# Adaptive layer-norm block with windowed top-k attention and routed expert mixing

A Trainium2 kernel in raw Bass, and a series of changes to it. Each change is traced through the code, then its result is given.

A prologue normalises and projects all of `x` into `hT_all` and `qT_all`, while small routing computations, which run on into the first steps, prepare per-batch gates and expert matrices. The main loop, `steps`, then handles 64 chunks of 128 rows as a software pipeline: at step `i` the engines together work on chunks from `i + 3` (row norms) down to `i - 3` (second modulation, expert matmul and output). PE does distances, transposes and matmuls into PSUM banks, ACT evacuates them and evaluates activations, DVE does the selection rounds, gpsimd does elementwise products, and sync moves rows and results by DMA. Buffers have one, two or four slots picked by `ph`. Counting semaphores order the engines: a wait for `k + 1` means chunk `k` is ready, and a lower count guards the reuse of a slot.

## The kernel

This version passes the check below. Parts that the changes do not touch are left out, as marked.

~~~python
from contextlib import ExitStack
import numpy as np
import concourse.bass as bass
from concourse import mybir
ALU = mybir.AluOpType
ACT = mybir.ActivationFunctionType
F32 = mybir.dt.float32
BF16 = mybir.dt.bfloat16
AX_X = mybir.AxisListType.X
P = 128
NB, T, D = 8, 1024, 128
NH, HD = 8, 16
WIN, TOPK = 64, 32
RANK = 4
NE, ER = 8, 64
NR, NG = 4, 2
TP = T + WIN
CH = P
NCH = NB * T // CH
CPB = T // CH
HALF = 512
VD = HD + 1
SW = 3 * WIN + 2 * HD
BIG = 1e30
GONE = -1e4
EPS_LN = 1e-5
GATE2 = 0.2 * 0.2
C_ID = 0
C_MASK = C_ID + P
C_UNF = C_MASK + SW
C_ROW = C_UNF + 2 * WIN
C_SELN = C_ROW + 3
C_SELQ = C_SELN + NG * NH
C_SELE = C_SELQ + NR * HD
C_BLK = C_SELE + HD
C_EXP = C_BLK + NG * NR
C_END = C_EXP + NE * ER
# ... lines 38 to 65 left out
def adaln_block(nc, x, encq, encv, w1, b1, w2, b2, base, hebu, hebv, dec, wr, amat, bmat, cin, wmod, consts, out):
    ctx = ExitStack()
    def sb(name, shape, dt=F32):
        return ctx.enter_context(nc.sbuf_tensor(name, shape, dt))
    def sem(name):
        return ctx.enter_context(nc.semaphore(name))
    with ctx:
# ... lines 73 to 166 left out
        psD = ctx.enter_context(nc.psum_tensor("psD", [P, 4, 512], F32))
        psW = ctx.enter_context(nc.psum_tensor("psW", [P, 2, 512], F32))
        psC = ctx.enter_context(nc.psum_tensor("psC", [P, 512], F32))
        psX = ctx.enter_context(nc.psum_tensor("psX", [P, 512], F32))
# ... lines 171 to 173 left out
        pC = psC[:, 0:NH * 2 * VD]
        pO = psX[:, 2 * P:3 * P]
        pAtt = psX[:, 3 * P:4 * P]
        pN2 = psX[:, 0:P]
        pY = psX[:, P:2 * P]
        pN = psW[0:NH, 0, 0:3 * WIN]
        pNN = psW[:, 0, 3 * WIN:3 * WIN + NH]
        con_in = sem("con_in")
        c_in = sem("c_in")
        wq_in = sem("wq_in")
        wts_in = sem("wts_in")
        bias_set = sem("bias_set")
        bf_set = sem("bf_set")
# ... lines 187 to 248 left out
        wt_ready = sem("wt_ready")
        wts_ready = sem("wts_ready")
        c_ready = sem("c_ready")
        cst_ready = sem("cst_ready")
        den_done = sem("den_done")
        rden_ready = sem("rden_ready")
        sq_ready = sem("sq_ready")
        nm_done = sem("nm_done")
        nb_done = sem("nb_done")
        rs_done = sem("rs_done")
        n2_ready = sem("n2_ready")
        n2g_ready = sem("n2g_ready")
        lnn_done = sem("lnn_done")
        rnn_ready = sem("rnn_ready")
        mix_step = sem("mix_step")
        osp_ready = sem("osp_ready")
        po_ready = sem("po_ready")
# ... lines 266 to 278 left out
        def need(eng, s, value):
            if isinstance(value, int) and value <= 0:
                return
            eng.wait_ge(s, value)
        def wait_alone(eng, s, value):
            if isinstance(value, int) and value <= 0:
                return
            eng.wait_ge(s, value)
            if not isinstance(value, int):
                eng.sem_inc(waits_alone, 1)
        ROWS_IN = 16 * (1 + NR + NG + NR)
        FIRST, LAST = -3, NCH + 2
        LOOP0, LOOP1, UNROLL = 5, 58, 4
        def steps(eng, step, routing=None):
            for i in range(FIRST, LOOP0):
                if routing and i <= 1:
                    routing(i)
                step(i, i % UNROLL)
            with eng.Fori(LOOP0, LOOP1, UNROLL) as i0:
                for u in range(UNROLL):
                    step(i0 + u, (LOOP0 + u) % UNROLL)
            for i in range(LOOP1 + UNROLL - 1, LAST + 1):
                step(i, i % UNROLL)
        def there(i, off):
            return not isinstance(i, int) or 0 <= i + off < NCH
        def column(k):
            return k * CH + (k // CPB) * WIN
        block = ctx.enter_context(nc.Block())
        @block.sync
        def _(sync):
            xh = x.rearrange("(n c p) d -> p n c d", c=4, p=P)
            for n in range(2):
                sync.dma_start(xp[:, n], xh[:, n]).then_inc(xp_in[n], 16)
            sync.dma_start(c_sb[:], cin).then_inc(c_in, 16)
            sync.dma_start(wmod_sb[:], wmod).then_inc(c_in, 16)
            sync.dma_start(con[:], consts).then_inc(con_in, 16)
            sync.dma_start(encq_sb[:], encq).then_inc(wq_in, 16)
            for dst, src in ((encv_sb, encv), (w1_sb, w1), (b1_sb, b1), (w2_sb, w2), (b2_sb, b2), (base_sb, base),
                             (hebu_sb, hebu), (hebv_sb, hebv), (dec_sb, dec), (wr_sb, wr), (a_sb, amat), (b_sb, bmat)):
                sync.dma_start(dst[:], src).then_inc(wts_in, 16)
            sync.dma_start(x0_sb[:], x.rearrange("(b t) d -> b t d", b=NB)[:, 0, :]).then_inc(wts_in, 16)
            for n in range(2, 4):
                sync.dma_start(xp[:, n], xh[:, n]).then_inc(xp_in[n], 16)
            with sync.Fori(4, 2 * NB - 3, 4) as n0:
                for u in range(4):
                    sync.wait_ge(xn_ready, n0 - 3 + u)
                    sync.dma_start(xp[:, u], xh[:, bass.ds(n0 + u, 1)].squeeze(1)).then_inc(xp_in[u], 16)
            xc = x.rearrange("(n p) d -> p n d", p=P)
            oc = out.rearrange("(n p) d -> p n d", p=P)
            def step(i, ph):
                k = i - 3
                if there(i, -3):
                    s = (ph - 3) % 2
                    sync.wait_ge(yo_ready, k + 1)
                    sync.dma_start(oc[:, bass.ds(k, 1)].squeeze(1), yo[:, s]).then_inc(out_in[s], 16)
                k, s = i + 3, (ph + 3) % 2
                if there(i, 3):
                    c0 = column(k)
                    need(sync, dist_ready, k - 1)
                    sync.dma_start(hst[:, s], hT_all[:, bass.ds(c0, 3 * WIN)]).then_inc(rows_in[s], 16)
                    for r in range(NR):
                        rows = slice(32 * r, 32 * r + HD + 1)
                        sync.dma_start(tst[rows, s, r], qT_all[rows, :, bass.ds(c0 + WIN, CH)]).then_inc(rows_in[s], 16)
                    sync.wait_ge(nst_ready, k + 1)
                    for g in range(NG):
                        sync.dma_start(sst[HD:P:32, s, g, 0:3 * WIN], nst[g:NH:NG, s]).then_inc(rows_in[s], 16)
                    for r in range(NR):
                        sync.dma_start(tst[32 * r + HD + 1:32 * r + HD + 2, s, r], nst[NG * r:NG * (r + 1), s, WIN:3 * WIN]).then_inc(rows_in[s], 16)
                k = i + 1
                if there(i, 1):
                    need(sync, att_ready, k - 3)
                    sync.dma_start(xs[:, (ph + 1) % 4], xc[:, bass.ds(k, 1)].squeeze(1)).then_inc(xs_in[(ph + 1) % 4], 16)
            sync.wait_ge(pads_ready, 2 * NB)
            sync.wait_ge(q_ready, 4 * NB)
            sync.wait_ge(hT_ready, 2 * NB)
            sync.wait_ge(ones_set, 7)
            steps(sync, step)
            for s in range(2):
                sync.wait_ge(out_in[s], 16 * NCH // 2)
        @block.gpsimd
        def _(pool):
            links = [0]
            def link(ins):
                links[0] += 1
                ins.then_inc(pool_chain, 1)
                pool.wait_ge(pool_chain, links[0])
            for col, value in enumerate((EPS_LN, 1e-8, 1.0, 0.0)):
                nc.gpsimd.memset(bias[:, col:col + 1], value).then_inc(bias_set, 1)
            nc.gpsimd.memset(udiag[:], 0.0).then_inc(ones_set, 1)
            for s in range(4):
                nc.gpsimd.memset(vst[:, s, :, :, HD:VD], 1.0).then_inc(ones_set, 1)
            nc.gpsimd.memset(tst[:], 0.0).then_inc(ones_set, 1)
            pool.wait_ge(con_in, 16)
            nc.gpsimd.tensor_copy(sst[:, :, :, 3 * WIN:3 * WIN + HD].rearrange("p s g e -> p (s g) e"),
                                  con[:, C_SELE:C_SELE + HD].unsqueeze(1).broadcast_to([P, 2 * NG, HD])).then_inc(ones_set, 1)
            nc.gpsimd.tensor_copy(ident_bf[:], ident).then_inc(bf_set, 1)
            nc.gpsimd.tensor_copy(mask_bf[:], con[:, C_MASK:C_MASK + SW]).then_inc(bf_set, 1)
            pool.wait_ge(wts_in, 16 * 13)
            pool.wait_ge(ones_set, 1)
            hk = NH * RANK
            for g in range(NG):
# ... lines 380 to 383 left out
            with pool.Fori(0, NB) as b:
                c0 = b * TP
                pool.wait_ge(hT_ready, 2 * b + 1)
                nc.gpsimd.tensor_copy(hT_all[:, bass.ds(c0, WIN)],
                                      hT_all[:, bass.ds(c0 + WIN, 1)].broadcast_to([P, WIN])).then_inc(pads_ready, 1)
                pool.wait_ge(q_ready, 4 * b + 2)
                nc.gpsimd.tensor_copy(qT_all[:, :, bass.ds(c0, WIN)],
                                      qT_all[:, :, bass.ds(c0 + WIN, 1)].broadcast_to([P, NG, WIN])).then_inc(pads_ready, 1)
            pool.wait_ge(aS_ready, 1)
            pool.wait_ge(pads_ready, 2 * NB)
            pool.wait_ge(q_ready, 4 * NB)
            def step(i, ph):
                k, s, s4 = i - 2, ph % 2, (ph - 2) % 4
                if there(i, -2):
                    q, hb = qh[:, s4, :, 0:HD], qh[:, s4, :, HD:2 * HD]
                    h3 = "p (h e) -> p h e"
                    pool.wait_ge(rnn_ready, k + 1)
                    nc.gpsimd.tensor_tensor(hsc[:], gat[:, s4], rnn[:, s], ALU.mult).then_inc(mix_step, 1)
                    pool.wait_ge(mix_step, 4 * k + 1)
                    nc.gpsimd.tensor_tensor(t2[:].rearrange(h3, h=NH), hb, hsc[:].unsqueeze(2).broadcast_to([P, NH, HD]),
                                            ALU.mult).then_inc(mix_step, 1)
                    pool.wait_ge(rden_ready, k + 1)
                    nc.gpsimd.tensor_tensor(t1[:].rearrange(h3, h=NH), cst[:, s, :, 0:HD],
                                            rden[:, s].unsqueeze(2).broadcast_to([P, NH, HD]), ALU.mult).then_inc(mix_step, 1)
                    pool.wait_ge(mix_step, 4 * k + 3)
                    nc.gpsimd.tensor_tensor(t1[:], t1[:], t2[:], ALU.add).then_inc(mix_step, 1)
                    pool.wait_ge(mix_step, 4 * k + 4)
                    need(pool, po_ready, k - 1)
                    nc.gpsimd.tensor_tensor(osp[:, s].rearrange(h3, h=NH), t1[:].rearrange(h3, h=NH), q,
                                            ALU.mult).then_inc(osp_ready, 1)
                k, s, s4 = i - 1, (ph - 1) % 2, (ph - 1) % 4
                if there(i, -1):
                    need(pool, wt_ready, 8 * (k - 1))
                    for w in range(2):
                        pool.wait_ge(wsel_ready, 2 * k + 1 + w)
                        heads = slice(4 * w, 4 * w + 4)
                        nc.gpsimd.tensor_tensor(
# ... lines 421 to 424 left out
                if there(i, 3):
                    b, c0 = k // CPB, column(k)
                    wait_alone(pool, dist_ready, k - 1)
                    nc.gpsimd.tensor_tensor(sst[:, s, :, 0:3 * WIN], qT_all[:, :, bass.ds(c0, 3 * WIN)],
                                            aS[:, :, bass.ds(b, 1)].broadcast_to([P, NG, 3 * WIN]), ALU.mult).then_inc(s_ready, 1)
                    wait_alone(pool, pn_ready, k - 1)
                    nc.gpsimd.tensor_tensor(selm[:, s], seln, aS[:, :, bass.ds(b, 1)].broadcast_to([P, NG, NH]),
                                            ALU.mult).then_inc(opnd_ready, 1)
                k, s4 = i + 1, (ph + 1) % 4
                if there(i, 1):
                    wait_alone(pool, n2_ready, k + 1)
                    wait_alone(pool, rnn_ready, k - 3)
                    nc.gpsimd.tensor_scalar(gat[:, s4], n2[:, s4], GATE2, 0.1, ALU.is_gt, ALU.mult).then_inc(n2g_ready, 1)
                    nc.gpsimd.tensor_scalar(n2g[:, s4], n2[:, s4], 1e-18, None, ALU.max).then_inc(n2g_ready, 1)
            def routing(i):
                if i == 0:
                    pool.wait_ge(r0_dve, 10)
                    for kt in range(2, 4):
                        nc.gpsimd.tensor_tensor(bsc[:, kt], b_sb[:, kt].unsqueeze(1).broadcast_to([P, NB, D]),
                                                gate_er[:, kt].unsqueeze(2).broadcast_to([P, NB, D]), ALU.mult).then_inc(bsc_ready, 1)
                if i == 1:
                    pool.wait_ge(pG_ready, 2)
            steps(pool, step, routing)
        @block.scalar
        def _(act):
            act.preload_act_table_set("natural_log_exp_and_others")
            act.wait_ge(c_in, 32)
            nc.scalar.activation(ec[:], c_sb[:], ACT.Exp, scale=-1.0).then_inc(ec_ready, 1)
            act.wait_ge(pmod_ready, 1)
            nc.scalar.activation(modT[:].rearrange("p j b -> p (j b)"), psC[:, 0:6 * NB], ACT.Copy).then_inc(modT_ready, 1)
            act.wait_ge(pmod_ready, 2)
            for j in range(2):
                nc.scalar.activation(modn[:, j * 384:(j + 1) * 384], psW[0:NB, j, 0:384], ACT.Copy).then_inc(modn_ready, 1)
            act.wait_ge(bias_set, 4)
            act.wait_ge(modT_ready, 2)
            act.wait_ge(con_in, 16)
            def invstd(n, u):
                act.wait_ge(mv_ready, 4 * n + 4)
                nc.scalar.activation(rs_p[:, u], mv_p[:, u, :, 1], ACT.Ln, bias=bias[:, 0:1]).then_inc(lnv_p, 1)
                act.wait_ge(lnv_p, n + 1)
                nc.scalar.activation(rs_p[:, u], rs_p[:, u], ACT.Exp, scale=-0.5).then_inc(rs_ready, 1)
            def columns(n):
                return bass.ds((n // 2) * TP + WIN + (n % 2) * HALF, HALF)
            def to_hT(n, u):
                b = n // 2
                act.wait_ge(pT_ready, n + 1)
                nc.scalar.activation(hT_all[:, columns(n)], psW[:, u % 2], ACT.Identity, bias=modT[:, 0, bass.ds(b, 1)],
                                     scale=modT[:, 1, bass.ds(b, 1)]).then_inc(hT_ready, 1)
            def to_q(n, u):
                for g in range(NG):
                    act.wait_ge(pq_ready, 2 * n + g + 1)
                    nc.scalar.activation(qT_all[:, g, columns(n)], psD[:, 2 * (u % 2) + g], ACT.Relu,
                                         bias=con[:, C_ROW + 2:C_ROW + 3],
                                         accum_out=qsum[:, g, u % 2, bass.ds(n // 2, 1)]).then_inc(q_ready, 1)
            invstd(0, 0)
            invstd(1, 1)
# ... lines 481 to 493 left out
            for g in range(NG):
                nc.scalar.activation(selheb[:, g, 1], psX[:, 256 + g * 64:320 + g * 64], ACT.Copy).then_inc(selheb_ready, 1)
            for s in range(2):
                nc.scalar.activation(sst[:, s, :, 3 * WIN + HD:SW], psX[:, 384:384 + NG * HD].rearrange("p (g e) -> p g e", g=NG),
                                     ACT.Copy).then_inc(selheb_ready, 1)
            act.wait_ge(pm1_ready, 1)
            nc.scalar.activation(h1[:], psX[0:64, 0:NB], ACT.Gelu, bias=b1_sb[:]).then_inc(h1_ready, 1)
            act.preload_act_table_set("natural_log_exp_and_others")
            act.wait_ge(p0_ready, 1)
            nc.scalar.activation(z8[:, 0:2].rearrange("p a b -> p (a b)"), psW[0:NB, 1, 0:256], ACT.Copy).then_inc(r0_act, 1)
            nc.scalar.activation(z8[:, 2], psW[0:NB, 1, 256:384], ACT.Relu).then_inc(r0_act, 1)
            act.wait_ge(r0_dve, 1)
            nc.scalar.activation(s8[:, 2], s8[:, 1], ACT.Ln).then_inc(r0_act, 1)
            act.wait_ge(r0_act, 3)
            nc.scalar.activation(s8[:, 3], s8[:, 2], ACT.Exp, scale=-0.5).then_inc(r0_act, 1)
            act.wait_ge(z_ready, 1)
            nc.scalar.activation(sp[:, 1], sp[:, 0], ACT.Abs).then_inc(sp_act, 1)
            act.wait_ge(sp_act, 1)
            nc.scalar.activation(sp[:, 2], sp[:, 1], ACT.Exp, scale=-1.0).then_inc(sp_act, 1)
            act.wait_ge(sp_dve, 1)
            nc.scalar.activation(sp[:, 4], sp[:, 3], ACT.Ln).then_inc(sp_act, 1)
            def routing(i):
                if i == -3:
                    act.wait_ge(r0_dve, 4)
                    nc.scalar.activation(s8[:, 7, 0:1], s8[:, 6, 1:2], ACT.Ln, bias=bias[0:NB, 0:1]).then_inc(r0_act, 1)
                    act.wait_ge(r0_act, 5)
                    nc.scalar.activation(s8[:, 7, 1:2], s8[:, 7, 0:1], ACT.Exp, scale=-0.5).then_inc(r0_act, 1)
                if i == -2:
                    act.wait_ge(r0_dve, 7)
                    nc.scalar.activation(s8[:, 11], s8[:, 8], ACT.Exp, bias=s8[:, 10, 0:1]).then_inc(r0_act, 1)
            def step(i, ph):
                k, s, s4 = i - 1, (ph - 1) % 2, (ph - 1) % 4
                if there(i, -1):
                    for w in range(2):
                        wk = work[:, s, w * 4 * WIN:(w + 1) * 4 * WIN]
                        act.wait_ge(picked, 16 * k + 15 + w)
                        nc.scalar.activation(wk, wk, ACT.Square).then_inc(square_done, 1)
                        act.wait_ge(square_done, 2 * k + 1 + w)
                        nc.scalar.activation(wk, wk, ACT.Exp, scale=-1.0).then_inc(wsel_ready, 1)
                k, s = i + 3, (ph + 3) % 2
                if there(i, 3):
                    need(act, pn_ready, k - 1)
                    nc.scalar.activation(sqs[:, s], qT_all[:, :, bass.ds(column(k), 3 * WIN)], ACT.Square).then_inc(sq_ready, 1)
                k, s, s4 = i + 1, (ph + 1) % 2, (ph + 1) % 4
                if there(i, 1):
                    act.wait_ge(dist_ready, k + 1)
                    need(act, picked, 16 * (k - 2) + 4)
                    e = key[:, s].rearrange("p (h j) -> p h j", h=NH)
                    nc.scalar.activation(e[0:WIN], pH[0:WIN, :, 0:WIN], ACT.Relu).then_inc(outer_ready, 1)
                if there(i, -2):
                    act.wait_ge(po_ready, i - 1)
                    nc.scalar.activation(oT[:, ph % 2], pO, ACT.Copy).then_inc(oT_ready, 1)
                if there(i, 1):
                    nc.scalar.activation(e[WIN:P], pH[WIN:P, :, 2 * WIN:3 * WIN], ACT.Relu).then_inc(outer_ready, 1)
                def to_wts(w):
                    if there(i, -1):
                        act.wait_ge(wt_ready, 8 * (i - 1) + 4 * w + 4)
                        need(act, c_ready, i - 2)
                        nc.scalar.activation(wts[:, (ph - 1) % 2, 4 * w:4 * w + 4].rearrange("p h t -> p (h t)"), psW[:, w],
                                             ACT.Copy).then_inc(wts_ready, 1)
                to_wts(0)
                if there(i, -2):
                    act.wait_ge(att_ready, i - 1)
                    nc.scalar.activation(x2[:, ph % 2], pAtt, ACT.Copy).then_inc(x2_ready, 1)
                k, s, s4 = i + 1, (ph + 1) % 2, (ph + 1) % 4
                if there(i, 1):
                    need(act, osp_ready, k - 3)
                    nc.scalar.activation(qh[:, s4], pQH, ACT.Copy).then_inc(qhs_ready, 1)
                to_wts(1)
                k, s = i - 3, (ph - 3) % 2
                if there(i, -3):
                    b = k // CPB
                    act.wait_ge(pn2_ready, k + 1)
                    need(act, y_ready, k - 1)
                    nc.scalar.activation(h2T[:, s], pN2, ACT.Identity, bias=modT[:, 3, bass.ds(b, 1)],
                                         scale=modT[:, 4, bass.ds(b, 1)]).then_inc(h2T_ready, 1)
                k, s = i + 1, (ph + 1) % 2
                if there(i, 1):
                    act.wait_ge(d2_ready, k + 1)
                    nc.scalar.activation(key[:, s], key[:, s], ACT.Ln, bias=bias[:, 1:2]).then_inc(ln_done, 1)
                    act.wait_ge(ln_done, k + 1)
                    nc.scalar.activation(key[:, s], key[:, s], ACT.Exp, scale=0.25).then_inc(key_ready, 1)
                k, s = i - 1, (ph - 1) % 2
                if there(i, -1):
                    act.wait_ge(c_ready, k + 1)
                    need(act, osp_ready, k - 1)
                    pc = pC.rearrange("p (h v e) -> p h v e", h=NH, v=2)
                    nc.scalar.activation(cst[0:WIN, s], pc[0:WIN, :, 0], ACT.Copy).then_inc(cst_ready, 1)
                    nc.scalar.activation(cst[WIN:P, s], pc[WIN:P, :, 1], ACT.Copy).then_inc(cst_ready, 1)
                k, s = i - 3, (ph - 3) % 2
                if there(i, -3):
                    act.wait_ge(y_ready, k + 1)
                    need(act, out_in[s], 16 * (k // 2))
                    nc.scalar.activation(yo[:, s], pY, ACT.Copy).then_inc(yo_ready, 1)
                k, s, s4 = i - 1, (ph - 1) % 2, (ph - 1) % 4
                if there(i, -1):
                    act.wait_ge(n2g_ready, 2 * (k + 1))
                    nc.scalar.activation(lnn[:], n2g[:, s4], ACT.Ln).then_inc(lnn_done, 1)
                    act.wait_ge(lnn_done, k + 1)
                    nc.scalar.activation(rnn[:, s], lnn[:], ACT.Exp, scale=-0.5).then_inc(rnn_ready, 1)
                k, s = i - 2, ph % 2
                if there(i, -2):
                    act.wait_ge(mvc_ready, k + 1)
                    nc.scalar.activation(lv_c[:], mv_c[:, s, 1:2], ACT.Ln, bias=bias[:, 0:1]).then_inc(lnc_done, 1)
                    nc.scalar.activation(nm_c[:], mv_c[:, s, 0:1], ACT.Copy, scale=-1.0).then_inc(nm_done, 1)
                k3, s3 = i + 3, (ph + 3) % 2
                if there(i, 3):
                    act.wait_ge(pn_ready, k3 + 1)
                    need(act, n2g_ready, 2 * (k3 - 3))
                    nc.scalar.activation(n2[:, (ph + 3) % 4], pNN, ACT.Copy, scale=-2.0).then_inc(n2_ready, 1)
                if there(i, -2):
                    act.wait_ge(lnc_done, k + 1)
                    nc.scalar.activation(rs_c[:, s:s + 1], lv_c[:], ACT.Exp, scale=-0.5).then_inc(rs_done, 1)
                if there(i, 3):
                    need(act, rows_in[s3], ROWS_IN * (k3 // 2))
                    nc.scalar.activation(nst[:, s3], pN, ACT.Copy).then_inc(nst_ready, 1)
                if there(i, -2):
                    act.wait_ge(nm_done, k + 1)
                    act.wait_ge(rs_done, k + 1)
                    nc.scalar.activation(nb_c[:], nm_c[:], ACT.Identity, bias=bias[:, 3:4], scale=rs_c[:, s:s + 1]).then_inc(nb_done, 1)
                k, s4 = i + 2, (ph + 2) % 4
                if there(i, 2):
                    act.wait_ge(v_ready, k + 1)
                    need(act, c_ready, k - 3)
                    nc.scalar.activation(vst[:, s4, :, :, 0:HD], pV.rearrange("p v (h e) -> p h v e", h=NH),
                                         ACT.Relu).then_inc(vst_ready, 1)
                k, s = i - 2, ph % 2
                if there(i, -2):
                    act.wait_ge(nb_done, k + 1)
                    need(act, pn2_ready, k - 1)
                    nc.scalar.activation(n_c[:, s], x2[:, s], ACT.Identity, bias=nb_c[:], scale=rs_c[:, s:s + 1]).then_inc(nc_ready, 1)
            act.wait_ge(pads_ready, 2 * NB)
            steps(act, step, routing)
        @block.vector
        def _(dve):
            links = [0]
            def link(ins):
                links[0] += 1
                ins.then_inc(dve_chain, 1)
                dve.wait_ge(dve_chain, links[0])
# ... lines 634 to 651 left out
            for g in range(NG):
                v.tensor_copy(selheb[:, g, 0], con[:, C_SELQ:C_SELQ + NR * HD]).then_inc(selheb_ready, 1)
            def stats(n, u):
                dve.wait_ge(xp_in[u], 16 * (n // 4) + 16)
                for c in range(4):
                    v.bn_stats(st_p[:, u, c], xp[:, u, c]).then_inc(st_ready, 1)
                for c in range(4):
                    wait_alone(dve, st_ready, 4 * n + c + 1)
                    v.bn_aggr(mv_p[:, u, c], st_p[:, u, c]).then_inc(mv_ready, 1)
            def normalise(n, u):
                dve.wait_ge(rs_ready, n + 1)
                need(dve, pT_ready, n - 1)
                for c in range(4):
                    last = v.tensor_scalar(xn[:, u % 2, c], xp[:, u, c], mv_p[:, u, c, 0:1],
                                           rs_p[:, u, c:c + 1], ALU.subtract, ALU.mult)
                last.then_inc(xn_ready, 1)
            def every_8th(b):
                dve.wait_ge(q_ready, 4 * b + 4)
                v.tensor_reduce(qsum8[:, :, bass.ds(b, 1)], qT_all[:, :, bass.ds(b * TP + WIN, T // 8, step=8)],
                                AX_X, ALU.add).then_inc(qsum8_ready, 1)
# ... lines 672 to 699 left out
            def gate_weights(pr):
                dve.wait_ge(pgate_ready, pr + 1)
                two = slice(2 * pr, 2 * pr + 2)
                gate_ps = psC[:].rearrange("p (b u d) -> p b u d", b=2, u=2)
                v.tensor_tensor(dec_b[:, two], dec_sb[:].unsqueeze(1).broadcast_to([P, 2, D]), gate_ps[:, :, 0], ALU.mult)
                v.tensor_copy(g_b[:, two], gate_ps[:, :, 1]).then_inc(gatew_ready, 1)
# ... lines 706 to 742 left out
            v.tensor_scalar(aS[:].rearrange("p g b -> p (g b)"), sp[:, 7], con[:, C_ROW:C_ROW + 1],
                            con[:, C_ROW + 1:C_ROW + 2], ALU.mult, ALU.add).then_inc(aS_ready, 1)
            dve.wait_ge(r0_pe, 1)
            v.tensor_copy(o0T[:], psX[:, 128:128 + NB]).then_inc(r0_dve, 1)
            gate_weights(2)
            dve.wait_ge(r0_pe, 2)
            link(v.tensor_tensor(z8[:, 7], psX[0:NB, 256:384], gn[:, 0], ALU.mult))
            link(v.tensor_tensor(z8[:, 7], z8[:, 7], x0_sb[:], ALU.add))
            link(v.bn_stats(s8[:, 9, 0:6], z8[:, 7]))
            v.bn_aggr(s8[:, 6, 0:2], s8[:, 9, 0:6]).then_inc(r0_dve, 1)
            gate_weights(3)
            dve.wait_ge(r0_act, 6)
            v.tensor_scalar(z8[:, 8], z8[:, 7], s8[:, 6, 0:1], s8[:, 7, 1:2], ALU.subtract, ALU.mult).then_inc(r0_dve, 1)
            dve.wait_ge(r0_pe, 3)
            link(v.tensor_tensor(h0T[:], psX[:, 136:136 + NB], modT[:, 4], ALU.mult))
            v.tensor_tensor(h0T[:], h0T[:], modT[:, 3], ALU.add).then_inc(r0_dve, 1)
            def routing(i):
                if i == -1:
                    dve.wait_ge(r0_pe, 4)
                    lg = s8[:, 8]
                    link(v.tensor_copy(lg, psX[0:NB, 144:144 + NE]))
                    link(v.max(s8[:, 9], lg))
                    v.tensor_scalar(s8[:, 10, 0:1], s8[:, 9, 0:1], -1.0, None, ALU.mult).then_inc(r0_dve, 1)
                    link(v.tensor_scalar(s8[:, 12], lg, s8[:, 9, 1:2], None, ALU.is_gt))
                    link(v.tensor_scalar(s8[:, 13], lg, s8[:, 9, 1:2], None, ALU.is_equal))
                    link(v.tensor_copy(s8[:, 14], s8[:, 13]))
                    for sh in (1, 2, 4):
                        link(v.tensor_copy(s8[:, 15], s8[:, 14]))
                        link(v.tensor_tensor(s8[:, 14, sh:NE], s8[:, 14, sh:NE], s8[:, 15, 0:NE - sh], ALU.add))
                    link(v.tensor_reduce(s8[:, 16, 0:1], s8[:, 12], AX_X, ALU.add))
                    link(v.tensor_scalar(s8[:, 16, 1:2], s8[:, 16, 0:1], -1.0, 2.0, ALU.mult, ALU.add))
                    link(v.tensor_scalar(s8[:, 17], s8[:, 14], s8[:, 16, 1:2], None, ALU.is_le))
                    link(v.tensor_tensor(s8[:, 17], s8[:, 17], s8[:, 13], ALU.mult))
                    link(v.tensor_tensor(s8[:, 17], s8[:, 17], s8[:, 12], ALU.add))
                    dve.wait_ge(r0_act, 7)
                    link(v.tensor_tensor(s8[:, 18], s8[:, 11], s8[:, 17], ALU.mult))
                    link(v.tensor_reduce(s8[:, 19, 0:1], s8[:, 18], AX_X, ALU.add))
                    link(v.reciprocal(s8[:, 19, 1:2], s8[:, 19, 0:1]))
                    v.tensor_scalar(s8[:, 20], s8[:, 18], s8[:, 19, 1:2], None, ALU.mult).then_inc(r0_dve, 1)
                    dve.wait_ge(r0_pe, 5)
                    v.tensor_copy(gateT[:], psX[0:NE, 152:152 + NB]).then_inc(r0_dve, 1)
                    dve.wait_ge(r0_pe, 6)
                    v.tensor_copy(gate_er[:].rearrange("p k b -> p (k b)"), psX[:, 160:160 + 4 * NB]).then_inc(r0_dve, 1)
                    dve.wait_ge(r0_dve, 10)
                    for kt in range(2):
                        v.tensor_tensor(bsc[:, kt], b_sb[:, kt].unsqueeze(1).broadcast_to([P, NB, D]),
                                        gate_er[:, kt].unsqueeze(2).broadcast_to([P, NB, D]), ALU.mult).then_inc(bsc_ready, 1)
                if i == 1:
                    expert_matrices(0)
            def expert_matrices(half):
                four = slice(4 * half, 4 * half + 4)
                dve.wait_ge(pG_ready, half + 1)
                need(dve, gb_ready, half)
                link(v.tensor_tensor(mI[:], (psC, psX)[half][:].rearrange("p (b d) -> p b d", b=4),
                                     ident.unsqueeze(1).broadcast_to([P, 4, D]), ALU.add))
                v.tensor_tensor(g_b[:, four], g_b[:, four], mI[:], ALU.mult).then_inc(gb_ready, 1)
            def rounds(i, ph, rnd, between=None, late=None):
                s = ph % 2
# ... lines 801 to 816 left out
            def step(i, ph):
# ... lines 818 to 825 left out
                if there(i, 1):
                    dve.wait_ge(qhs_ready, k + 1)
                    e = key[:, s].rearrange("p (h j) -> p h j", h=NH)
                    v.scalar_tensor_tensor(out=e, in0=pH[:, :, WIN:2 * WIN], scalar=0.0, in1=e, op0=ALU.max, op1=ALU.min).then_inc(d2_ready, 1)
                if there(i, 0):
                    rounds(i, ph, 2)
# ... lines 832 to 844 left out
                def late():
                    if there(i, -1):
                        dve.wait_ge(den_done, i)
                        v.reciprocal(rden[:, (ph - 1) % 2], den[:, (ph - 1) % 2]).then_inc(rden_ready, 1)
# ... lines 849 to 855 left out
        def _(pe):
# ... lines 857 to 873 left out
            def to_pT(n, u):
                pe.wait_ge(xn_ready, n + 1)
                need(pe, hT_ready, n - 1)
                for c in range(4):
                    last = nc.tensor.transpose(psW[:, u % 2, c * P:(c + 1) * P], xn[:, u % 2, c], ident)
                last.then_inc(pT_ready, 1)
            def to_pq(n, u):
                pe.wait_ge(hT_ready, n + 1)
                for g in range(NG):
                    mm(psD[:, 2 * (u % 2) + g], encq_sb[:, g],
                       hT_all[:, bass.ds((n // 2) * TP + WIN + (n % 2) * HALF, HALF)],
                       start=True, stop=True).then_inc(pq_ready, 1)
# ... lines 886 to 892 left out
            for n in range(2 * NB - 3, 2 * NB):
                if n + 1 < 2 * NB:
                    to_pT(n + 1, n + 1)
                to_pq(n, n)
            def gate_rows(pr):
                pe.wait_ge(gates_n_ready, 1)
                need(pe, gatew_ready, pr)
                for j in range(2):
                    last = mm(psC[:, j * 256:(j + 1) * 256], con[0:NB, 2 * pr + j:2 * pr + j + 1].broadcast_to([NB, P]),
                              gn[:].rearrange("b u d -> b (u d)"), start=True, stop=True)
                last.then_inc(pgate_ready, 1)
# ... lines 904 to 912 left out
            for g in range(NG):
                o = psW[0:NB, 1, 0:256].rearrange("p (a r g e) -> p a r g e", a=2, r=NR, g=NG)[:, :, :, g]
                mm(o, qT_all[:, g, first], selheb[:, g].rearrange("p a (r e) -> p a r e", r=NR), start=True, stop=True)
            mm(psW[0:NB, 1, 256:384], hT_all[:, first], encv_sb[:], start=True, stop=True).then_inc(p0_ready, 1)
            pe.wait_ge(h1_ready, 1)
            for g in range(NG):
# ... lines 919 to 921 left out
            pe.wait_ge(z_ready, 1)
            pe.wait_ge(r0_dve, 2)
            nc.tensor.transpose(psX[:, 128:128 + NB], z8[:, 6], con[0:NB, 0:NB]).then_inc(r0_pe, 1)
            gate_rows(2)
            pe.wait_ge(r0_dve, 3)
            mm(psX[0:NB, 256:384], o0T[:], dec_sb[:], start=True, stop=True).then_inc(r0_pe, 1)
            gate_rows(3)
            pe.wait_ge(r0_dve, 5)
            nc.tensor.transpose(psX[:, 136:136 + NB], z8[:, 8], con[0:NB, 0:NB]).then_inc(r0_pe, 1)
            pe.wait_ge(bf_set, 2)
            pe.wait_ge(ones_set, 7)
            def routing(i):
                if i == -2:
                    pe.wait_ge(r0_dve, 6)
                    mm(psX[0:NB, 144:144 + NE], h0T[:], wr_sb[:], start=True, stop=True).then_inc(r0_pe, 1)
                if i == -1:
                    pe.wait_ge(r0_dve, 8)
                    nc.tensor.transpose(psX[0:NE, 152:152 + NB], s8[:, 20], con[0:NB, 0:NB]).then_inc(r0_pe, 1)
                    pe.wait_ge(r0_dve, 9)
                    for kt in range(4):
                        last = mm(psX[:, 160 + kt * NB:160 + (kt + 1) * NB], con[0:NE, C_EXP + kt * P:C_EXP + (kt + 1) * P],
                                  gateT[:], start=True, stop=True)
                    last.then_inc(r0_pe, 1)
                if i == 0:
                    pe.wait_ge(bsc_ready, 4)
                    pe.wait_ge(gatew_ready, NB // 2)
                    for half, bank in enumerate((psC, psX)):
                        for kt in range(4):
                            last = mm(bank[:], a_sb[:, kt], bsc[:, kt, 4 * half:4 * half + 4].rearrange("p b d -> p (b d)"),
                                      start=(kt == 0), stop=(kt == 3))
                        last.then_inc(pG_ready, 1)
            def bank_of(r):
                return psD[:, r].rearrange("p (g x) -> p g x", g=NG)
            def distances(s, r):
                mm(bank_of(r)[:, :, 0:SW], ident_bf[:], mask_bf[:].unsqueeze(1).broadcast_to([P, NG, SW]), start=True,
                   stop=False, skip_group_check=True)
                for g in range(NG):
                    last = mm(bank_of(r)[:, g, 0:SW], tst[:, s, r, g], sst[:, s, g], start=False, stop=(g == NG - 1),
                              skip_group_check=True)
                return last
            def step(i, ph):
                s = ph % 2
                if there(i, -2):
                    pe.wait_ge(osp_ready, i - 1)
                    need(pe, yo_ready, i - 3)
                    nc.tensor.transpose(pO, osp[:, s], ident).then_inc(po_ready, 1)
                def weights_T(w):
                    k, s = i - 1, (ph - 1) % 2
                    if there(i, -1):
                        pe.wait_ge(w_ready, 2 * k + 1 + w)
                        if w == 0:
                            need(pe, nst_ready, min(k + 4, NCH) if isinstance(k, int) else k + 4)
                        need(pe, wts_ready, 2 * k - 1 + w)
                        if w == 1:
                            need(pe, vst_ready, min(k + 3, NCH) if isinstance(k, int) else k + 3)
                        for h in range(4 * w, 4 * w + 4):
                            nc.tensor.transpose(psW[:, w, (h % 4) * P:(h % 4 + 1) * P], wun[:, s, h],
                                                ident).then_inc(wt_ready, 1)
                weights_T(0)
                s, x4 = ph % 2, (ph - 2) % 4
                if there(i, -2):
                    k = i - 2
                    pe.wait_ge(xs_in[x4], 16 * (k // 4) + 16)
                    pe.wait_ge(oT_ready, k + 1)
                    mm(pAtt, ident, xs[:, x4], start=True, stop=False)
                    mm(pAtt, oT[:, s], dec_b[:, bass.ds(k // CPB, 1)].squeeze(1), start=False, stop=True).then_inc(att_ready, 1)
                weights_T(1)
                k, s = i - 3, (ph - 3) % 2
                if there(i, -3):
                    pe.wait_ge(nc_ready, k + 1)
                    need(pe, x2_ready, min(k + 2, NCH) if isinstance(k, int) else k + 2)
                    nc.tensor.transpose(pN2, n_c[:, s], ident).then_inc(pn2_ready, 1)
                k, s, s4 = i - 1, (ph - 1) % 2, (ph - 1) % 4
                if there(i, -1):
                    if isinstance(i, int) and i == 1:
                        pe.wait_ge(gb_ready, 2)
                    need(pe, cst_ready, 2 * k)
                    pe.wait_ge(vst_ready, k + 1)
                    for h in range(NH):
                        if h % 4 == 0:
                            pe.wait_ge(wts_ready, 2 * k + 1 + h // 4)
                        last = mm(pC[:, h * 2 * VD:(h + 1) * 2 * VD], wts[:, s, h],
# ... lines 1004 to 1006 left out
                if there(i, -3):
                    pe.wait_ge(h2T_ready, k + 1)
                    mm(pY, ident, x2[:, s], start=True, stop=False)
                    mm(pY, h2T[:, s], g_b[:, bass.ds(k // CPB, 1)].squeeze(1), start=False, stop=True).then_inc(y_ready, 1)
                k, s = i + 3, (ph + 3) % 2
                if there(i, 3):
                    pe.wait_ge(opnd_ready, k + 1)
                    need(pe, nst_ready, k)
                    need(pe, wts_ready, 2 * (k - 3))
                    pe.wait_ge(sq_ready, k + 1)
                    for g in range(NG):
                        mm(pN, selm[:, s, g], sqs[:, s, g], start=(g == 0), stop=(g == NG - 1))
                    for g in range(NG):
                        last = mm(pNN, sqs[:, s, g, WIN:3 * WIN], seln[:, g], start=(g == 0), stop=(g == NG - 1))
                    last.then_inc(pn_ready, 1)
                k, s = i + 2, (ph + 2) % 2
                if there(i, 2):
                    pe.wait_ge(rows_in[s], ROWS_IN * (k // 2) + ROWS_IN)
                    need(pe, vst_ready, k)
                    need(pe, wts_ready, 2 * (k - 2))
# ... lines 1027 to 1034 left out
def kernel(**inputs):
# ... lines 1036 to 1038 left out
    def padded(w):
        w = w.reshape(w.shape[:-1] + (NR, NG, HD))
        w = np.moveaxis(w, -2, -3)
        w = np.pad(w, [(0, 0)] * (w.ndim - 1) + [(0, 32 - HD)])
        return w.reshape(w.shape[:-3] + (NG, P))
# ... lines 1044 to 1065 left out
    args = [nc.dram_tensor(k, v.shape, F32, kind="ExternalInput").ap() for k, v in arrays.items()]
    args.append(nc.dram_tensor("out_0", (NB * T, D), F32, kind="ExternalOutput").ap())
# ... lines 1068 to 1071 left out
~~~

## The check

Each version is built for the chip and then run in the instruction-level simulator with its race detector on. The run must end, and the outputs must be finite and agree with the reference within bounds. A version can fail by a data race (a PSUM bank conflict among them), a semaphore race, a deadlock, NaN or inf, wrong values, a read of memory that it has not written, or a refusal by the build. The simulator fills memory that was never written with NaN and refuses most reads of bytes that still belong to an earlier tile.

## Change 1, to the kernel above

This one passes the check and is taken as given; later changes start from it.

~~~diff
--- before.py
+++ after.py
@@ -252,7 +252,6 @@
         cst_ready = sem("cst_ready")
         den_done = sem("den_done")
         rden_ready = sem("rden_ready")
-        sq_ready = sem("sq_ready")
         nm_done = sem("nm_done")
         nb_done = sem("nb_done")
         rs_done = sem("rs_done")
@@ -430,6 +429,8 @@
                     wait_alone(pool, pn_ready, k - 1)
                     nc.gpsimd.tensor_tensor(selm[:, s], seln, aS[:, :, bass.ds(b, 1)].broadcast_to([P, NG, NH]),
                                             ALU.mult).then_inc(opnd_ready, 1)
+                    win = qT_all[:, :, bass.ds(c0, 3 * WIN)]
+                    nc.gpsimd.tensor_tensor(sqs[:, s], win, win, ALU.mult).then_inc(opnd_ready, 1)
                 k, s4 = i + 1, (ph + 1) % 4
                 if there(i, 1):
                     wait_alone(pool, n2_ready, k + 1)
@@ -530,21 +531,24 @@
                         nc.scalar.activation(wk, wk, ACT.Square).then_inc(square_done, 1)
                         act.wait_ge(square_done, 2 * k + 1 + w)
                         nc.scalar.activation(wk, wk, ACT.Exp, scale=-1.0).then_inc(wsel_ready, 1)
-                k, s = i + 3, (ph + 3) % 2
-                if there(i, 3):
-                    need(act, pn_ready, k - 1)
-                    nc.scalar.activation(sqs[:, s], qT_all[:, :, bass.ds(column(k), 3 * WIN)], ACT.Square).then_inc(sq_ready, 1)
+                k, s = i - 3, (ph - 3) % 2
+                if there(i, -3):
+                    act.wait_ge(nb_done, k + 1)
+                    need(act, pn2_ready, k - 1)
+                    nc.scalar.activation(n_c[:, s], x2[:, s], ACT.Identity, bias=nb_c[:], scale=rs_c[:, s:s + 1]).then_inc(nc_ready, 1)
+                if there(i, -2):
+                    act.wait_ge(po_ready, i - 1)
+                    nc.scalar.activation(oT[:, ph % 2], pO, ACT.Copy).then_inc(oT_ready, 1)
                 k, s, s4 = i + 1, (ph + 1) % 2, (ph + 1) % 4
                 if there(i, 1):
                     act.wait_ge(dist_ready, k + 1)
                     need(act, picked, 16 * (k - 2) + 4)
                     e = key[:, s].rearrange("p (h j) -> p h j", h=NH)
                     nc.scalar.activation(e[0:WIN], pH[0:WIN, :, 0:WIN], ACT.Relu).then_inc(outer_ready, 1)
+                    nc.scalar.activation(e[WIN:P], pH[WIN:P, :, 2 * WIN:3 * WIN], ACT.Relu).then_inc(outer_ready, 1)
                 if there(i, -2):
-                    act.wait_ge(po_ready, i - 1)
-                    nc.scalar.activation(oT[:, ph % 2], pO, ACT.Copy).then_inc(oT_ready, 1)
-                if there(i, 1):
-                    nc.scalar.activation(e[WIN:P], pH[WIN:P, :, 2 * WIN:3 * WIN], ACT.Relu).then_inc(outer_ready, 1)
+                    act.wait_ge(att_ready, i - 1)
+                    nc.scalar.activation(x2[:, ph % 2], pAtt, ACT.Copy).then_inc(x2_ready, 1)
                 def to_wts(w):
                     if there(i, -1):
                         act.wait_ge(wt_ready, 8 * (i - 1) + 4 * w + 4)
@@ -552,9 +556,6 @@
                         nc.scalar.activation(wts[:, (ph - 1) % 2, 4 * w:4 * w + 4].rearrange("p h t -> p (h t)"), psW[:, w],
                                              ACT.Copy).then_inc(wts_ready, 1)
                 to_wts(0)
-                if there(i, -2):
-                    act.wait_ge(att_ready, i - 1)
-                    nc.scalar.activation(x2[:, ph % 2], pAtt, ACT.Copy).then_inc(x2_ready, 1)
                 k, s, s4 = i + 1, (ph + 1) % 2, (ph + 1) % 4
                 if there(i, 1):
                     need(act, osp_ready, k - 3)
@@ -617,12 +618,6 @@
                     need(act, c_ready, k - 3)
                     nc.scalar.activation(vst[:, s4, :, :, 0:HD], pV.rearrange("p v (h e) -> p h v e", h=NH),
                                          ACT.Relu).then_inc(vst_ready, 1)
-                k, s = i - 2, ph % 2
-                if there(i, -2):
-                    act.wait_ge(nb_done, k + 1)
-                    need(act, pn2_ready, k - 1)
-                    nc.scalar.activation(n_c[:, s], x2[:, s], ACT.Identity, bias=nb_c[:], scale=rs_c[:, s:s + 1]).then_inc(nc_ready, 1)
-            act.wait_ge(pads_ready, 2 * NB)
             steps(act, step, routing)
         @block.vector
         def _(dve):
@@ -783,6 +778,7 @@
                     v.tensor_copy(gateT[:], psX[0:NE, 152:152 + NB]).then_inc(r0_dve, 1)
                     dve.wait_ge(r0_pe, 6)
                     v.tensor_copy(gate_er[:].rearrange("p k b -> p (k b)"), psX[:, 160:160 + 4 * NB]).then_inc(r0_dve, 1)
+                if i == 0:
                     dve.wait_ge(r0_dve, 10)
                     for kt in range(2):
                         v.tensor_tensor(bsc[:, kt], b_sb[:, kt].unsqueeze(1).broadcast_to([P, NB, D]),
@@ -925,13 +921,13 @@
             gate_rows(2)
             pe.wait_ge(r0_dve, 3)
             mm(psX[0:NB, 256:384], o0T[:], dec_sb[:], start=True, stop=True).then_inc(r0_pe, 1)
-            gate_rows(3)
-            pe.wait_ge(r0_dve, 5)
-            nc.tensor.transpose(psX[:, 136:136 + NB], z8[:, 8], con[0:NB, 0:NB]).then_inc(r0_pe, 1)
             pe.wait_ge(bf_set, 2)
             pe.wait_ge(ones_set, 7)
             def routing(i):
                 if i == -2:
+                    gate_rows(3)
+                    pe.wait_ge(r0_dve, 5)
+                    nc.tensor.transpose(psX[:, 136:136 + NB], z8[:, 8], con[0:NB, 0:NB]).then_inc(r0_pe, 1)
                     pe.wait_ge(r0_dve, 6)
                     mm(psX[0:NB, 144:144 + NE], h0T[:], wr_sb[:], start=True, stop=True).then_inc(r0_pe, 1)
                 if i == -1:
@@ -1010,10 +1006,9 @@
                     mm(pY, h2T[:, s], g_b[:, bass.ds(k // CPB, 1)].squeeze(1), start=False, stop=True).then_inc(y_ready, 1)
                 k, s = i + 3, (ph + 3) % 2
                 if there(i, 3):
-                    pe.wait_ge(opnd_ready, k + 1)
+                    pe.wait_ge(opnd_ready, 2 * (k + 1))
                     need(pe, nst_ready, k)
                     need(pe, wts_ready, 2 * (k - 3))
-                    pe.wait_ge(sq_ready, k + 1)
                     for g in range(NG):
                         mm(pN, selm[:, s, g], sqs[:, s, g], start=(g == 0), stop=(g == NG - 1))
                     for g in range(NG):
~~~

## Change 2, on top of change 1

~~~diff
--- before.py
+++ after.py
@@ -177,7 +177,7 @@
         pN2 = psX[:, 0:P]
         pY = psX[:, P:2 * P]
         pN = psW[0:NH, 0, 0:3 * WIN]
-        pNN = psW[:, 0, 3 * WIN:3 * WIN + NH]
+        pNN = psC[:, NH * 2 * VD:NH * 2 * VD + NH]
         con_in = sem("con_in")
         c_in = sem("c_in")
         wq_in = sem("wq_in")
@@ -255,6 +255,7 @@
         nm_done = sem("nm_done")
         nb_done = sem("nb_done")
         rs_done = sem("rs_done")
+        nn_ready = sem("nn_ready")
         n2_ready = sem("n2_ready")
         n2g_ready = sem("n2g_ready")
         lnn_done = sem("lnn_done")
@@ -430,6 +431,7 @@
                     nc.gpsimd.tensor_tensor(selm[:, s], seln, aS[:, :, bass.ds(b, 1)].broadcast_to([P, NG, NH]),
                                             ALU.mult).then_inc(opnd_ready, 1)
                     win = qT_all[:, :, bass.ds(c0, 3 * WIN)]
+                    wait_alone(pool, nn_ready, k - 1)
                     nc.gpsimd.tensor_tensor(sqs[:, s], win, win, ALU.mult).then_inc(opnd_ready, 1)
                 k, s4 = i + 1, (ph + 1) % 4
                 if there(i, 1):
@@ -546,6 +548,11 @@
                     e = key[:, s].rearrange("p (h j) -> p h j", h=NH)
                     nc.scalar.activation(e[0:WIN], pH[0:WIN, :, 0:WIN], ACT.Relu).then_inc(outer_ready, 1)
                     nc.scalar.activation(e[WIN:P], pH[WIN:P, :, 2 * WIN:3 * WIN], ACT.Relu).then_inc(outer_ready, 1)
+                k, s4 = i + 2, (ph + 2) % 4
+                if there(i, 2):
+                    act.wait_ge(nn_ready, k + 1)
+                    need(act, n2g_ready, 2 * (k - 3))
+                    nc.scalar.activation(n2[:, s4], pNN, ACT.Copy, scale=-2.0).then_inc(n2_ready, 1)
                 if there(i, -2):
                     act.wait_ge(att_ready, i - 1)
                     nc.scalar.activation(x2[:, ph % 2], pAtt, ACT.Copy).then_inc(x2_ready, 1)
@@ -598,14 +605,11 @@
                     nc.scalar.activation(lv_c[:], mv_c[:, s, 1:2], ACT.Ln, bias=bias[:, 0:1]).then_inc(lnc_done, 1)
                     nc.scalar.activation(nm_c[:], mv_c[:, s, 0:1], ACT.Copy, scale=-1.0).then_inc(nm_done, 1)
                 k3, s3 = i + 3, (ph + 3) % 2
-                if there(i, 3):
-                    act.wait_ge(pn_ready, k3 + 1)
-                    need(act, n2g_ready, 2 * (k3 - 3))
-                    nc.scalar.activation(n2[:, (ph + 3) % 4], pNN, ACT.Copy, scale=-2.0).then_inc(n2_ready, 1)
                 if there(i, -2):
                     act.wait_ge(lnc_done, k + 1)
                     nc.scalar.activation(rs_c[:, s:s + 1], lv_c[:], ACT.Exp, scale=-0.5).then_inc(rs_done, 1)
                 if there(i, 3):
+                    act.wait_ge(pn_ready, k3 + 1)
                     need(act, rows_in[s3], ROWS_IN * (k3 // 2))
                     nc.scalar.activation(nst[:, s3], pN, ACT.Copy).then_inc(nst_ready, 1)
                 if there(i, -2):
@@ -961,6 +965,15 @@
                     pe.wait_ge(osp_ready, i - 1)
                     need(pe, yo_ready, i - 3)
                     nc.tensor.transpose(pO, osp[:, s], ident).then_inc(po_ready, 1)
+                k, s = i + 2, (ph + 2) % 2
+                if there(i, 2):
+                    need(pe, n2_ready, k)
+                    need(pe, cst_ready, 2 * (k - 3))
+                    if isinstance(i, int) and i in (0, 1):
+                        pe.wait_ge(gb_ready, 1 + i)
+                    for g in range(NG):
+                        last = mm(pNN, sqs[:, s, g, WIN:3 * WIN], seln[:, g], start=(g == 0), stop=(g == NG - 1))
+                    last.then_inc(nn_ready, 1)
                 def weights_T(w):
                     k, s = i - 1, (ph - 1) % 2
                     if there(i, -1):
@@ -989,8 +1002,7 @@
                     nc.tensor.transpose(pN2, n_c[:, s], ident).then_inc(pn2_ready, 1)
                 k, s, s4 = i - 1, (ph - 1) % 2, (ph - 1) % 4
                 if there(i, -1):
-                    if isinstance(i, int) and i == 1:
-                        pe.wait_ge(gb_ready, 2)
+                    need(pe, n2_ready, min(k + 4, NCH) if isinstance(k, int) else k + 4)
                     need(pe, cst_ready, 2 * k)
                     pe.wait_ge(vst_ready, k + 1)
                     for h in range(NH):
@@ -1010,9 +1022,7 @@
                     need(pe, nst_ready, k)
                     need(pe, wts_ready, 2 * (k - 3))
                     for g in range(NG):
-                        mm(pN, selm[:, s, g], sqs[:, s, g], start=(g == 0), stop=(g == NG - 1))
-                    for g in range(NG):
-                        last = mm(pNN, sqs[:, s, g, WIN:3 * WIN], seln[:, g], start=(g == 0), stop=(g == NG - 1))
+                        last = mm(pN, selm[:, s, g], sqs[:, s, g], start=(g == 0), stop=(g == NG - 1))
                     last.then_inc(pn_ready, 1)
                 k, s = i + 2, (ph + 2) % 2
                 if there(i, 2):
~~~

The change moves `pNN` into `psC`, computes it one step later under `nn_ready`, and copies it to `n2` on ACT before the `x2` and `qh` copies. Two things are to be checked: whether PE's writes over `psC` in `routing(0)` follow ACT's reads of `pNN`, and whether the `gb_ready` values awaited before `pNN` can be reached while ACT waits on `nn_ready`.

PE's `routing(0)` overwrites all 512 columns of `psC` after waits for `bsc_ready` of 4 and `gatew_ready` of 4. Two of the four `bsc` products come from DVE's `routing(0)`, behind DVE's `step(-1)` and its wait for `qhs_ready` of 1. ACT issues that `qh` copy behind chunk 1's `n2` copy, and ScalarE is strict FIFO. The reads of `pNN` for chunks 0 and 1 therefore precede the overwrite.

At step 0, `k = i + 2 = 2`, ACT executes `act.wait_ge(nn_ready, k + 1)`, a wait for 3; two `pNN` products exist. PE gives the third only after `pe.wait_ge(gb_ready, 1 + i)`, a wait for 1 at `i = 0`. The first `gb_ready` comes from `expert_matrices(0)`, which DVE calls in `routing(1)`, after its `step(0)`.

DVE's `step(0)` stops at `dve.wait_ge(qhs_ready, k + 1)` with `k = 1`, a wait for 2. That increment belongs to ACT's `qh` copy of step 0, now behind the parked `n2` copy. ACT waits for PE, PE for DVE and DVE for ACT: the circle is closed.

Verdict: it deadlocks.

Result: the version deadlocked.

~~~text
DeadlockException: Deadlock detected!
simulate(): machine quiescent with 41 timeline(s) still parked — deadlock:
  core 0 I-1448: parked on SemWait { wait: SyncWait { sync_type: semaphore, id: 181, ant_name: Some("nn_ready"), wait_mode: sem_ge_imm, wait_value: Some(3), wait_reg: None }, receive_overhead_ns: 8 }
  core 0 I-1449: parked on DeviceAcquire { device: Engine { engine: Activation, component: WAIT_STAGE }, role: OTHER, parts: DeviceParts { mask: 65535, mode: 0 } }
  core 0 I-1451: parked on DeviceAcquire { device: Engine { engine: Activation, component: WAIT_STAGE }, role: OTHER, parts: DeviceParts { mask: 65535, mode: 0 } }
  core 0 I-1453: parked on DeviceAcquire { device: Engine { engine: Activation, component: WAIT_STAGE }, role: OTHER, parts: DeviceParts { mask: 65535, mode: 0 } }
[cut]
~~~

## Change 3, on top of change 1

~~~diff
--- before.py
+++ after.py
@@ -177,7 +177,7 @@
         pN2 = psX[:, 0:P]
         pY = psX[:, P:2 * P]
         pN = psW[0:NH, 0, 0:3 * WIN]
-        pNN = psW[:, 0, 3 * WIN:3 * WIN + NH]
+        pNN = psC[:, NH * 2 * VD:NH * 2 * VD + NH]
         con_in = sem("con_in")
         c_in = sem("c_in")
         wq_in = sem("wq_in")
@@ -255,6 +255,7 @@
         nm_done = sem("nm_done")
         nb_done = sem("nb_done")
         rs_done = sem("rs_done")
+        nn_ready = sem("nn_ready")
         n2_ready = sem("n2_ready")
         n2g_ready = sem("n2g_ready")
         lnn_done = sem("lnn_done")
@@ -430,6 +431,7 @@
                     nc.gpsimd.tensor_tensor(selm[:, s], seln, aS[:, :, bass.ds(b, 1)].broadcast_to([P, NG, NH]),
                                             ALU.mult).then_inc(opnd_ready, 1)
                     win = qT_all[:, :, bass.ds(c0, 3 * WIN)]
+                    wait_alone(pool, nn_ready, k - 1)
                     nc.gpsimd.tensor_tensor(sqs[:, s], win, win, ALU.mult).then_inc(opnd_ready, 1)
                 k, s4 = i + 1, (ph + 1) % 4
                 if there(i, 1):
@@ -560,6 +562,11 @@
                 if there(i, 1):
                     need(act, osp_ready, k - 3)
                     nc.scalar.activation(qh[:, s4], pQH, ACT.Copy).then_inc(qhs_ready, 1)
+                k, s4 = i + 2, (ph + 2) % 4
+                if there(i, 2):
+                    act.wait_ge(nn_ready, k + 1)
+                    need(act, n2g_ready, 2 * (k - 3))
+                    nc.scalar.activation(n2[:, s4], pNN, ACT.Copy, scale=-2.0).then_inc(n2_ready, 1)
                 to_wts(1)
                 k, s = i - 3, (ph - 3) % 2
                 if there(i, -3):
@@ -598,14 +605,11 @@
                     nc.scalar.activation(lv_c[:], mv_c[:, s, 1:2], ACT.Ln, bias=bias[:, 0:1]).then_inc(lnc_done, 1)
                     nc.scalar.activation(nm_c[:], mv_c[:, s, 0:1], ACT.Copy, scale=-1.0).then_inc(nm_done, 1)
                 k3, s3 = i + 3, (ph + 3) % 2
-                if there(i, 3):
-                    act.wait_ge(pn_ready, k3 + 1)
-                    need(act, n2g_ready, 2 * (k3 - 3))
-                    nc.scalar.activation(n2[:, (ph + 3) % 4], pNN, ACT.Copy, scale=-2.0).then_inc(n2_ready, 1)
                 if there(i, -2):
                     act.wait_ge(lnc_done, k + 1)
                     nc.scalar.activation(rs_c[:, s:s + 1], lv_c[:], ACT.Exp, scale=-0.5).then_inc(rs_done, 1)
                 if there(i, 3):
+                    act.wait_ge(pn_ready, k3 + 1)
                     need(act, rows_in[s3], ROWS_IN * (k3 // 2))
                     nc.scalar.activation(nst[:, s3], pN, ACT.Copy).then_inc(nst_ready, 1)
                 if there(i, -2):
@@ -941,6 +945,7 @@
                 if i == 0:
                     pe.wait_ge(bsc_ready, 4)
                     pe.wait_ge(gatew_ready, NB // 2)
+                    pe.wait_ge(n2_ready, 2)
                     for half, bank in enumerate((psC, psX)):
                         for kt in range(4):
                             last = mm(bank[:], a_sb[:, kt], bsc[:, kt, 4 * half:4 * half + 4].rearrange("p b d -> p (b d)"),
@@ -961,6 +966,15 @@
                     pe.wait_ge(osp_ready, i - 1)
                     need(pe, yo_ready, i - 3)
                     nc.tensor.transpose(pO, osp[:, s], ident).then_inc(po_ready, 1)
+                k, s = i + 2, (ph + 2) % 2
+                if there(i, 2):
+                    need(pe, n2_ready, k)
+                    need(pe, cst_ready, 2 * (k - 3))
+                    if isinstance(i, int) and i in (0, 1):
+                        pe.wait_ge(gb_ready, 1 + i)
+                    for g in range(NG):
+                        last = mm(pNN, sqs[:, s, g, WIN:3 * WIN], seln[:, g], start=(g == 0), stop=(g == NG - 1))
+                    last.then_inc(nn_ready, 1)
                 def weights_T(w):
                     k, s = i - 1, (ph - 1) % 2
                     if there(i, -1):
@@ -1006,13 +1020,11 @@
                     mm(pY, h2T[:, s], g_b[:, bass.ds(k // CPB, 1)].squeeze(1), start=False, stop=True).then_inc(y_ready, 1)
                 k, s = i + 3, (ph + 3) % 2
                 if there(i, 3):
-                    pe.wait_ge(opnd_ready, 2 * (k + 1))
+                    pe.wait_ge(opnd_ready, k + 1)
                     need(pe, nst_ready, k)
                     need(pe, wts_ready, 2 * (k - 3))
                     for g in range(NG):
-                        mm(pN, selm[:, s, g], sqs[:, s, g], start=(g == 0), stop=(g == NG - 1))
-                    for g in range(NG):
-                        last = mm(pNN, sqs[:, s, g, WIN:3 * WIN], seln[:, g], start=(g == 0), stop=(g == NG - 1))
+                        last = mm(pN, seln[:, g], sqs[:, s, g], start=(g == 0), stop=(g == NG - 1))
                     last.then_inc(pn_ready, 1)
                 k, s = i + 2, (ph + 2) % 2
                 if there(i, 2):
~~~

The change moves `pNN` into `psC` under `nn_ready`, copies it to `n2` after `qh`, and issues the `pN` matmuls with `seln` after a wait for `k + 1` on `opnd_ready`. Two things are to be checked: whether `seln` gives `pN` the weighting that `nst` must carry, and whether that `opnd_ready` value guarantees chunk `k`'s `sqs` is written before PE reads it.

Gpsimd forms `selm` as `seln` times `aS`, and scales the `sst` window by the same `aS`. The `pN` matmul now uses `seln[:, g]`, so `nst` holds squared norms without `aS`, while the cross terms built from `sst` keep it. Sync copies these rows into `sst` and `tst`, so the distances mix two weightings. That fault shows only as values in the finished output.

`opnd_ready` still rises by two per chunk: `selm` first, then `sqs`. PE's threshold is now `k + 1`. At `i = -3`, `k = 0`, PE waits for 1, and chunk 0's `selm` alone supplies it. The `sqs` product is the next gpsimd instruction, and its own increment would make the count 2; PE does not wait for that.

PE's `mm(pN, seln[:, g], sqs[:, s, g], ...)` may therefore start while `sqs[:, 0]` has no contents at all, this being the slot's first use. The matmul reads `sqs` memory that was never written. This happens in the first step, long before any output carries the wrong weighting.

Verdict: it reads memory that it has not written, or goes out of bounds.

Result: the version read memory that it had not written, or went out of bounds.

~~~text
RuntimeError: Attempt to read data for sbuf tensor sqs (id: 61) accessed memory that's uninitialized
~~~

## Change 4, on top of change 1

~~~diff
--- before.py
+++ after.py
@@ -398,18 +398,19 @@
                     h3 = "p (h e) -> p h e"
                     pool.wait_ge(rnn_ready, k + 1)
                     nc.gpsimd.tensor_tensor(hsc[:], gat[:, s4], rnn[:, s], ALU.mult).then_inc(mix_step, 1)
-                    pool.wait_ge(mix_step, 4 * k + 1)
+                    pool.wait_ge(cst_ready, 2 * (k + 1))
+                    nc.gpsimd.tensor_tensor(t1[:].rearrange(h3, h=NH), cst[:, s, :, 0:HD], q, ALU.mult).then_inc(mix_step, 1)
+                    pool.wait_ge(mix_step, 5 * k + 1)
                     nc.gpsimd.tensor_tensor(t2[:].rearrange(h3, h=NH), hb, hsc[:].unsqueeze(2).broadcast_to([P, NH, HD]),
                                             ALU.mult).then_inc(mix_step, 1)
+                    pool.wait_ge(mix_step, 5 * k + 3)
+                    nc.gpsimd.tensor_tensor(t2[:].rearrange(h3, h=NH), t2[:].rearrange(h3, h=NH), q, ALU.mult).then_inc(mix_step, 1)
                     pool.wait_ge(rden_ready, k + 1)
-                    nc.gpsimd.tensor_tensor(t1[:].rearrange(h3, h=NH), cst[:, s, :, 0:HD],
+                    nc.gpsimd.tensor_tensor(t1[:].rearrange(h3, h=NH), t1[:].rearrange(h3, h=NH),
                                             rden[:, s].unsqueeze(2).broadcast_to([P, NH, HD]), ALU.mult).then_inc(mix_step, 1)
-                    pool.wait_ge(mix_step, 4 * k + 3)
-                    nc.gpsimd.tensor_tensor(t1[:], t1[:], t2[:], ALU.add).then_inc(mix_step, 1)
-                    pool.wait_ge(mix_step, 4 * k + 4)
                     need(pool, po_ready, k - 1)
-                    nc.gpsimd.tensor_tensor(osp[:, s].rearrange(h3, h=NH), t1[:].rearrange(h3, h=NH), q,
-                                            ALU.mult).then_inc(osp_ready, 1)
+                    pool.wait_ge(mix_step, 5 * k + 5)
+                    nc.gpsimd.tensor_tensor(osp[:, s], t1[:], t2[:], ALU.add).then_inc(osp_ready, 1)
                 k, s, s4 = i - 1, (ph - 1) % 2, (ph - 1) % 4
                 if there(i, -1):
                     need(pool, wt_ready, 8 * (k - 1))
~~~

The change multiplies `cst` and the `hb` term by `q` separately on gpsimd, scales by `rden` afterwards and adds last into `osp`, with five `mix_step` increments per chunk. Two things are to be checked: whether each `mix_step` threshold implies that the `hsc`, `t1` or `t2` read next is complete, and whether the earlier `t1` write follows the previous chunk's `osp` read of `t1`.

Per chunk, gpsimd issues `hsc` (count 5k + 1), `t1` from `cst` (5k + 2), `t2` (5k + 3), `t2` times `q` (5k + 4) and `t1` times `rden` (5k + 5), then `osp`. GpSimd is strict FIFO on each Q7 core (the Trainium skill, "TensorE: Matmul & The Clock Gate"), so counts rise in issue order. The wait for 5k + 1 covers `hsc` before `t2` reads it. The wait for 5k + 3 covers `t2` before its second product, and also the first `t1`, which the `rden` product reads later. The wait for 5k + 5 covers both operands of the final add.

Chunk `k`'s first `t1` write follows chunk `k - 1`'s `osp`, which reads `t1`: the write stands behind gpsimd's wait for `rnn_ready` of k + 1, ACT makes that `rnn` behind its wait for `po_ready` of k, and PE gives that count behind its wait for `osp_ready` of k.

The earlier read of `cst` has its own wait, `cst_ready` at 2(k + 1), which is both halves. ACT refills that slot for chunk `k + 2` only after `osp_ready` reaches `k + 1`, and chunk `k`'s `osp` follows the read.

Verdict: it passes the check.

Result: the version passed the check.

## Change 5, on top of change 1

~~~diff
--- before.py
+++ after.py
@@ -177,7 +177,7 @@
         pN2 = psX[:, 0:P]
         pY = psX[:, P:2 * P]
         pN = psW[0:NH, 0, 0:3 * WIN]
-        pNN = psW[:, 0, 3 * WIN:3 * WIN + NH]
+        pNN = psC[:, NH * 2 * VD:NH * 2 * VD + NH]
         con_in = sem("con_in")
         c_in = sem("c_in")
         wq_in = sem("wq_in")
@@ -255,6 +255,7 @@
         nm_done = sem("nm_done")
         nb_done = sem("nb_done")
         rs_done = sem("rs_done")
+        nn_ready = sem("nn_ready")
         n2_ready = sem("n2_ready")
         n2g_ready = sem("n2g_ready")
         lnn_done = sem("lnn_done")
@@ -430,6 +431,7 @@
                     nc.gpsimd.tensor_tensor(selm[:, s], seln, aS[:, :, bass.ds(b, 1)].broadcast_to([P, NG, NH]),
                                             ALU.mult).then_inc(opnd_ready, 1)
                     win = qT_all[:, :, bass.ds(c0, 3 * WIN)]
+                    wait_alone(pool, nn_ready, k - 1)
                     nc.gpsimd.tensor_tensor(sqs[:, s], win, win, ALU.mult).then_inc(opnd_ready, 1)
                 k, s4 = i + 1, (ph + 1) % 4
                 if there(i, 1):
@@ -598,14 +600,11 @@
                     nc.scalar.activation(lv_c[:], mv_c[:, s, 1:2], ACT.Ln, bias=bias[:, 0:1]).then_inc(lnc_done, 1)
                     nc.scalar.activation(nm_c[:], mv_c[:, s, 0:1], ACT.Copy, scale=-1.0).then_inc(nm_done, 1)
                 k3, s3 = i + 3, (ph + 3) % 2
-                if there(i, 3):
-                    act.wait_ge(pn_ready, k3 + 1)
-                    need(act, n2g_ready, 2 * (k3 - 3))
-                    nc.scalar.activation(n2[:, (ph + 3) % 4], pNN, ACT.Copy, scale=-2.0).then_inc(n2_ready, 1)
                 if there(i, -2):
                     act.wait_ge(lnc_done, k + 1)
                     nc.scalar.activation(rs_c[:, s:s + 1], lv_c[:], ACT.Exp, scale=-0.5).then_inc(rs_done, 1)
                 if there(i, 3):
+                    act.wait_ge(pn_ready, k3 + 1)
                     need(act, rows_in[s3], ROWS_IN * (k3 // 2))
                     nc.scalar.activation(nst[:, s3], pN, ACT.Copy).then_inc(nst_ready, 1)
                 if there(i, -2):
@@ -961,6 +960,15 @@
                     pe.wait_ge(osp_ready, i - 1)
                     need(pe, yo_ready, i - 3)
                     nc.tensor.transpose(pO, osp[:, s], ident).then_inc(po_ready, 1)
+                k, s = i + 2, (ph + 2) % 2
+                if there(i, 2):
+                    need(pe, n2_ready, k)
+                    need(pe, cst_ready, 2 * (k - 3))
+                    if isinstance(i, int) and i in (0, 1):
+                        pe.wait_ge(gb_ready, 1 + i)
+                    for g in range(NG):
+                        last = mm(pNN, sqs[:, s, g, WIN:3 * WIN], seln[:, g], start=(g == 0), stop=(g == NG - 1))
+                    last.then_inc(nn_ready, 1)
                 def weights_T(w):
                     k, s = i - 1, (ph - 1) % 2
                     if there(i, -1):
@@ -989,8 +997,7 @@
                     nc.tensor.transpose(pN2, n_c[:, s], ident).then_inc(pn2_ready, 1)
                 k, s, s4 = i - 1, (ph - 1) % 2, (ph - 1) % 4
                 if there(i, -1):
-                    if isinstance(i, int) and i == 1:
-                        pe.wait_ge(gb_ready, 2)
+                    need(pe, n2_ready, min(k + 4, NCH) if isinstance(k, int) else k + 4)
                     need(pe, cst_ready, 2 * k)
                     pe.wait_ge(vst_ready, k + 1)
                     for h in range(NH):
@@ -1010,9 +1017,7 @@
                     need(pe, nst_ready, k)
                     need(pe, wts_ready, 2 * (k - 3))
                     for g in range(NG):
-                        mm(pN, selm[:, s, g], sqs[:, s, g], start=(g == 0), stop=(g == NG - 1))
-                    for g in range(NG):
-                        last = mm(pNN, sqs[:, s, g, WIN:3 * WIN], seln[:, g], start=(g == 0), stop=(g == NG - 1))
+                        last = mm(pN, selm[:, s, g], sqs[:, s, g], start=(g == 0), stop=(g == NG - 1))
                     last.then_inc(pn_ready, 1)
                 k, s = i + 2, (ph + 2) % 2
                 if there(i, 2):
~~~

The change moves `pNN` into `psC`, computes it one step later under `nn_ready`, takes the `pNN` copy out of its place in ACT's `step`, and adds `n2_ready` waits on PE. Two things are to be checked: whether `n2_ready` reaches every value that PE and gpsimd wait for, and whether the `gb_ready` values awaited before `pNN` can be reached at that point.

The removed ACT line wrote `n2` and carried `.then_inc(n2_ready, 1)`, once per chunk. ACT's `step` is printed whole, and after the diff no line in it increments `n2_ready`, so the count is 0. At `i = -2`, `k = 0`, PE's `need(pe, n2_ready, k)` is skipped and chunk 0's `pNN` goes through. At `i = -1`, `k = 1`, PE waits for 1 and parks. Gpsimd at `i = -1` reaches `wait_alone(pool, n2_ready, k + 1)` with `k = 0`, also a wait for 1, and parks before reading the unwritten `n2`.

Chunk 2's `pN` matmuls stand later in PE's `step(-1)`, behind that wait. ACT at `i = -1` waits for `pn_ready` of 3 and parks, so its third `nst` copy is not made. Sync parks at `nst_ready` of 3, and DVE, in step 0, at `qhs_ready` of 2, since ACT's next `qh` copy belongs to step 0.

The `gb_ready` waits apply only at `i` of 0 and 1. PE does not get that far: it is held at step -1 by `n2_ready`.

Verdict: it deadlocks.

Result: the version deadlocked.

~~~text
DeadlockException: Deadlock detected!
simulate(): machine quiescent with 34 timeline(s) still parked — deadlock:
  core 0 I-1436: parked on SemWait { wait: SyncWait { sync_type: semaphore, id: 156, ant_name: Some("pn_ready"), wait_mode: sem_ge_imm, wait_value: Some(3), wait_reg: None }, receive_overhead_ns: 4 }
  core 0 I-151: parked on SemWait { wait: SyncWait { sync_type: semaphore, id: 157, ant_name: Some("nst_ready"), wait_mode: sem_ge_imm, wait_value: Some(3), wait_reg: None }, receive_overhead_ns: 0 }
  core 0 I-2869: parked on SemWait { wait: SyncWait { sync_type: semaphore, id: 167, ant_name: Some("qhs_ready"), wait_mode: sem_ge_imm, wait_value: Some(2), wait_reg: None }, receive_overhead_ns: 7 }
[cut]
~~~
